# Layer-2 layer-norm statistics in phase A: taken one turn later in the Vector stream, with the GpSimd scale computation re-sequenced to match

A Trainium2 kernel in raw Bass, reviewed for correctness before it was run.

## The reference

~~~python
import numpy as np
import jax
import jax.numpy as jnp
def _softmax(x, axis=-1):
    return jax.nn.softmax(x, axis=axis)
def _gelu(x):
    return jax.nn.gelu(x, approximate=True)
def _silu(x):
    return jax.nn.silu(x)
def _sigmoid(x):
    return jax.nn.sigmoid(x)
def _layernorm(x, axis=-1, eps=1e-05):
    m = jnp.mean(x, axis=axis, keepdims=True)
    v = jnp.var(x, axis=axis, keepdims=True)
    return (x - m) / jnp.sqrt(v + eps)
def _scatter_add(tgt, idx, src, axis=0):
    return tgt.at[idx].add(src)
def _segment_sum(src, seg, n):
    return jax.ops.segment_sum(src, seg, n)
kernel_name = 'mk_adj_preln_d4_adj_r2_a4d994'
def setup_inputs(seed: int=0):
    np.random.seed(seed)
    _w = jnp.asarray
    def _rec_inputs():
        import jax
        import jax.numpy as jnp
        _gk = jax.random.key(seed)
        x = 7.22e-05 + 1 * jax.random.normal(jax.random.fold_in(_gk, 1), (16, 512, 128), jnp.float32)
        _w = (1.0 + jnp.arange(512, dtype=jnp.float32)) ** (-0.5)
        _w = _w / _w.mean()
        _pij = jnp.clip(0.00390625 * _w[:, None] * _w[None, :], 0.0, 1.0)
        _a = jax.random.uniform(jax.random.fold_in(_gk, 2), (512, 512)) < _pij
        _a = jnp.logical_or(_a, jnp.swapaxes(_a, -1, -2))
        _a = jnp.logical_or(_a, jnp.eye(512, dtype=bool))
        _af = _a.astype(jnp.float32)
        _af = _af * jax.random.uniform(jax.random.fold_in(_gk, 3), (512, 512), jnp.float32, 0.05, 0.000976562)
        adj = _af
        return (x, adj)
    x, adj = _rec_inputs()
    def _L0_gnn_setup():
        import jax, jax.numpy as jnp
        import numpy as np
        N_STEPS = 8
        SPATIAL_SCALE = 1.0
        key = jax.random.key(seed)
        ks = jax.random.split(key, 6)
        B, N, D = (32, 512, 128)
        x = jax.random.normal(ks[0], (B, N, D), dtype=jnp.float32)
        adj_mx = jax.random.uniform(ks[1], (N, N), dtype=jnp.float32) / N
        alpha_train = jnp.ones((N,), dtype=jnp.float32)
        w = jnp.eye(D, dtype=jnp.float32) + 0.01 * jax.random.normal(ks[2], (D, D), dtype=jnp.float32)
        d = jax.random.uniform(ks[3], (D,), dtype=jnp.float32)
        fc_in_w = jax.random.normal(ks[4], (D, D), dtype=jnp.float32) * (1.0 / np.sqrt(D))
        fc_in_b = jnp.zeros((D,), dtype=jnp.float32)
        return {'x': x, 'adj_mx': adj_mx, 'alpha_train': alpha_train, 'w': w, 'd': d, 'fc_in_w': fc_in_w, 'fc_in_b': fc_in_b, 'vt': 0}
    _L0_gnn_all = _L0_gnn_setup()
    _L0_gnn_in = {k: v for k, v in _L0_gnn_all.items() if k in ('alpha_train', 'w', 'd', 'fc_in_w', 'fc_in_b')}
    del _L0_gnn_all
    def _L1_gnn_setup():
        import jax, jax.numpy as jnp
        import numpy as np
        B, N, C, D = (8, 1024, 128, 128)
        NEG = -1e+16
        key = jax.random.key(seed)
        k1, k2, k3, k4, k5 = jax.random.split(key, 5)
        inputs = jax.random.normal(k1, (B, N, C), dtype=jnp.float32)
        graph = jax.random.bernoulli(k2, 0.5, (N, N)).astype(jnp.float32)
        W = jax.random.normal(k3, (C, D), dtype=jnp.float32) * (1.0 / np.sqrt(C))
        b_lin = jax.random.normal(k4, (D,), dtype=jnp.float32) * 0.02
        b = jax.random.normal(k5, (D,), dtype=jnp.float32)
        return {'inputs': inputs, 'graph': graph, 'W': W, 'b_lin': b_lin, 'b': b}
    _L1_gnn_all = _L1_gnn_setup()
    _L1_gnn_in = {k: v for k, v in _L1_gnn_all.items() if k in ('W', 'b_lin', 'b')}
    del _L1_gnn_all
    def _L2_gnn_setup():
        import jax, jax.numpy as jnp
        import numpy as np
        EPS = 1e-05
        def _batchnorm(x, gamma, beta):
            mu = jnp.mean(x, axis=0)
            var = jnp.var(x, axis=0)
            return (x - mu) * jax.lax.rsqrt(var + EPS) * gamma + beta
        key = jax.random.key(seed)
        ks = jax.random.split(key, 4)
        b, n, d, h, o = (32, 1024, 128, 256, 128)
        features = jax.random.normal(ks[0], (b, n, d), dtype=jnp.float32)
        A = jax.random.uniform(ks[1], (n, n), dtype=jnp.float32)
        lim1 = float(np.sqrt(6.0 / (d + h)))
        W1 = jax.random.uniform(ks[2], (h, d), minval=-lim1, maxval=lim1, dtype=jnp.float32)
        b1 = jnp.zeros((h,), jnp.float32)
        lim2 = float(np.sqrt(6.0 / (h + o)))
        W2 = jax.random.uniform(ks[3], (o, h), minval=-lim2, maxval=lim2, dtype=jnp.float32)
        b2 = jnp.zeros((o,), jnp.float32)
        g1 = jnp.ones((h,), jnp.float32)
        be1 = jnp.zeros((h,), jnp.float32)
        g2 = jnp.ones((o,), jnp.float32)
        be2 = jnp.zeros((o,), jnp.float32)
        return {'features': features, 'A': A, 'W1': W1, 'b1': b1, 'g1': g1, 'be1': be1, 'W2': W2, 'b2': b2, 'g2': g2, 'be2': be2}
    _L2_gnn_all = _L2_gnn_setup()
    _L2_gnn_in = {k: v for k, v in _L2_gnn_all.items() if k in ('W1', 'b1', 'g1', 'be1', 'W2', 'b2', 'g2', 'be2')}
    del _L2_gnn_all
    def _L3_gnn_setup():
        import jax, jax.numpy as jnp
        import numpy as np
        B, T, D, H = (64, 1024, 128, 128)
        MAX_SKIP = 4
        def _lstm_last(Wih, Whh, bih, bhh, xs):
            N, _, Hd = xs.shape
            bias = bih + bhh
            def step(carry, x_t):
                h, c = carry
                g = x_t @ Wih.T + h @ Whh.T + bias
                i, f, gg, o = jnp.split(g, 4, axis=-1)
                c = jax.nn.sigmoid(f) * c + jax.nn.sigmoid(i) * jnp.tanh(gg)
                h = jax.nn.sigmoid(o) * jnp.tanh(c)
                return ((h, c), None)
            init = (jnp.zeros((N, Hd), xs.dtype), jnp.zeros((N, Hd), xs.dtype))
            (h_last, _), _ = jax.lax.scan(step, init, jnp.swapaxes(xs, 0, 1))
            return h_last
        key = jax.random.key(seed)
        ks = jax.random.split(key, 8)
        s = 0.05
        x = jax.random.normal(ks[0], (B, T, D), jnp.float32)
        adj = jax.random.uniform(ks[1], (T, T), jnp.float32) / T
        Wg0 = jax.random.normal(ks[2], (D, H), jnp.float32) * s
        bg0 = jnp.zeros((H,), jnp.float32)
        Wg1 = jax.random.normal(ks[3], (H, H), jnp.float32) * s
        bg1 = jnp.zeros((H,), jnp.float32)
        Wih = jax.random.normal(ks[4], (MAX_SKIP, 4 * H, H), jnp.float32) * s
        Whh = jax.random.normal(ks[5], (MAX_SKIP, 4 * H, H), jnp.float32) * s
        bih = jax.random.normal(ks[6], (MAX_SKIP, 4 * H), jnp.float32) * s
        bhh = jax.random.normal(ks[7], (MAX_SKIP, 4 * H), jnp.float32) * s
        return dict(x=x, adj=adj, Wg0=Wg0, bg0=bg0, Wg1=Wg1, bg1=bg1, Wih=Wih, Whh=Whh, bih=bih, bhh=bhh)
    _L3_gnn_all = _L3_gnn_setup()
    _L3_gnn_in = {k: v for k, v in _L3_gnn_all.items() if k in ('Wg0', 'bg0', 'Wg1', 'bg1', 'Wih', 'Whh', 'bih', 'bhh')}
    del _L3_gnn_all
    return {'x': x, 'adj': adj, 'L0_gnn_alpha_train': _L0_gnn_in['alpha_train'], 'L0_gnn_w': _L0_gnn_in['w'], 'L0_gnn_d': _L0_gnn_in['d'], 'L0_gnn_fc_in_w': _L0_gnn_in['fc_in_w'], 'L0_gnn_fc_in_b': _L0_gnn_in['fc_in_b'], 'L1_gnn_W': _L1_gnn_in['W'], 'L1_gnn_b_lin': _L1_gnn_in['b_lin'], 'L1_gnn_b': _L1_gnn_in['b'], 'L2_gnn_W1': _L2_gnn_in['W1'], 'L2_gnn_b1': _L2_gnn_in['b1'], 'L2_gnn_g1': _L2_gnn_in['g1'], 'L2_gnn_be1': _L2_gnn_in['be1'], 'L2_gnn_W2': _L2_gnn_in['W2'], 'L2_gnn_b2': _L2_gnn_in['b2'], 'L2_gnn_g2': _L2_gnn_in['g2'], 'L2_gnn_be2': _L2_gnn_in['be2'], 'L3_gnn_Wg0': _L3_gnn_in['Wg0'], 'L3_gnn_bg0': _L3_gnn_in['bg0'], 'L3_gnn_Wg1': _L3_gnn_in['Wg1'], 'L3_gnn_bg1': _L3_gnn_in['bg1'], 'L3_gnn_Wih': _L3_gnn_in['Wih'], 'L3_gnn_Whh': _L3_gnn_in['Whh'], 'L3_gnn_bih': _L3_gnn_in['bih'], 'L3_gnn_bhh': _L3_gnn_in['bhh']}
def reference(x, adj, L0_gnn_alpha_train, L0_gnn_w, L0_gnn_d, L0_gnn_fc_in_w, L0_gnn_fc_in_b, L1_gnn_W, L1_gnn_b_lin, L1_gnn_b, L2_gnn_W1, L2_gnn_b1, L2_gnn_g1, L2_gnn_be1, L2_gnn_W2, L2_gnn_b2, L2_gnn_g2, L2_gnn_be2, L3_gnn_Wg0, L3_gnn_bg0, L3_gnn_Wg1, L3_gnn_bg1, L3_gnn_Wih, L3_gnn_Whh, L3_gnn_bih, L3_gnn_bhh):
    import jax
    import jax.numpy as jnp
    def _L0_gnn_ref(x, adj_mx, alpha_train, w, d, fc_in_w, fc_in_b, vt):
        import jax, jax.numpy as jnp
        import numpy as np
        N_STEPS = 8
        SPATIAL_SCALE = 1.0
        x0 = jax.lax.stop_gradient(x)
        h = jnp.einsum('bnd,ed->bne', x, fc_in_w) + fc_in_b
        alph = jax.nn.sigmoid(alpha_train)[:, None]
        d_clamped = jnp.clip(d, 0.0, 1.0)
        w_eff = w * d_clamped @ w.T
        dt = jnp.float32(SPATIAL_SCALE / N_STEPS)
        def euler_step(h, _):
            ax = jnp.einsum('nm,bmd->bnd', adj_mx, h)
            f = alph * 0.5 * (ax - h) + h @ w_eff - h + x0
            return (h + dt * f, None)
        h, _ = jax.lax.scan(euler_step, h, None, length=N_STEPS)
        return h
    def _L1_gnn_ref(inputs, graph, W, b_lin, b):
        import jax, jax.numpy as jnp
        import numpy as np
        B, N, C, D = (8, 1024, 128, 128)
        NEG = -1e+16
        h = jnp.einsum('bnc,cd->bnd', inputs, W) + b_lin
        scores = jnp.einsum('bnd,bmd->bnm', h, h) * graph[None, :, :]
        scores = jnp.where(scores == 0.0, NEG, scores)
        attention = jax.nn.softmax(scores, axis=2)
        return jnp.einsum('bnm,bmd->bnd', attention, h) + b
    def _L2_gnn_ref(features, A, W1, b1, g1, be1, W2, b2, g2, be2):
        import jax, jax.numpy as jnp
        import numpy as np
        EPS = 1e-05
        def _batchnorm(x, gamma, beta):
            mu = jnp.mean(x, axis=0)
            var = jnp.var(x, axis=0)
            return (x - mu) * jax.lax.rsqrt(var + EPS) * gamma + beta
        b, n, d = features.shape
        A_norm = A + jnp.eye(n, dtype=A.dtype)
        deg = jnp.sum(A_norm, axis=0) + jnp.sum(A_norm, axis=1) - jnp.diagonal(A_norm)
        dinv = jax.lax.rsqrt(deg)
        A_hat = A_norm * dinv[:, None] * dinv[None, :]
        agg = jnp.einsum('nm,bmd->bnd', A_hat, features)
        x = agg.reshape(-1, d)
        h = jax.nn.relu(_batchnorm(x @ W1.T + b1, g1, be1))
        out = h @ W2.T + b2
        out = _batchnorm(out, g2, be2)
        return out.reshape(b, n, -1)
    def _L3_gnn_ref(x, adj, Wg0, bg0, Wg1, bg1, Wih, Whh, bih, bhh):
        import jax, jax.numpy as jnp
        import numpy as np
        B, T, D, H = (64, 1024, 128, 128)
        MAX_SKIP = 4
        def _lstm_last(Wih, Whh, bih, bhh, xs):
            N, _, Hd = xs.shape
            bias = bih + bhh
            def step(carry, x_t):
                h, c = carry
                g = x_t @ Wih.T + h @ Whh.T + bias
                i, f, gg, o = jnp.split(g, 4, axis=-1)
                c = jax.nn.sigmoid(f) * c + jax.nn.sigmoid(i) * jnp.tanh(gg)
                h = jax.nn.sigmoid(o) * jnp.tanh(c)
                return ((h, c), None)
            init = (jnp.zeros((N, Hd), xs.dtype), jnp.zeros((N, Hd), xs.dtype))
            (h_last, _), _ = jax.lax.scan(step, init, jnp.swapaxes(xs, 0, 1))
            return h_last
        h = jax.nn.relu(jnp.einsum('ts,bsh->bth', adj, x @ Wg0 + bg0))
        h = jax.nn.relu(jnp.einsum('ts,bsh->bth', adj, h @ Wg1 + bg1))
        Bv, Tv, Hd = h.shape
        for p in range(1, MAX_SKIP + 1):
            nw = Tv // p
            wins = h[:, :nw * p, :].reshape(Bv * nw, p, Hd)
            last = _lstm_last(Wih[p - 1], Whh[p - 1], bih[p - 1], bhh[p - 1], wins)
            idx = jnp.arange(nw) * p + (p - 1)
            h = h.at[:, idx, :].set(last.reshape(Bv, nw, Hd))
        return h
    h = jnp.maximum(_layernorm(x, axis=-1), 0.0)
    x = x + _L0_gnn_ref(h, adj, L0_gnn_alpha_train, L0_gnn_w, L0_gnn_d, L0_gnn_fc_in_w, L0_gnn_fc_in_b, 0)
    h = jnp.maximum(_layernorm(x, axis=-1), 0.0)
    x = x + _L1_gnn_ref(h, adj, L1_gnn_W, L1_gnn_b_lin, L1_gnn_b)
    h = jnp.maximum(_layernorm(x, axis=-1), 0.0)
    x = x + _L2_gnn_ref(h, adj, L2_gnn_W1, L2_gnn_b1, L2_gnn_g1, L2_gnn_be1, L2_gnn_W2, L2_gnn_b2, L2_gnn_g2, L2_gnn_be2)
    h = jnp.maximum(_layernorm(x, axis=-1), 0.0)
    x = x + _L3_gnn_ref(h, adj, L3_gnn_Wg0, L3_gnn_bg0, L3_gnn_Wg1, L3_gnn_bg1, L3_gnn_Wih, L3_gnn_Whh, L3_gnn_bih, L3_gnn_bhh)
    return x
_drawn_inputs = setup_inputs
def setup_inputs(seed=0):
    import zlib
    import numpy as np
    out = dict(_drawn_inputs(seed))
    spreads = {'L0_gnn_alpha_train': (1.0, 0.6),
     'L0_gnn_fc_in_b': (0.0, 0.276),
     'L2_gnn_b1': (0.0, 0.8),
     'L2_gnn_g1': (1.0, 0.2),
     'L2_gnn_be1': (0.0, 0.1),
     'L2_gnn_b2': (0.0, 0.8),
     'L2_gnn_g2': (1.0, 0.2),
     'L2_gnn_be2': (0.0, 0.1),
     'L3_gnn_bg0': (0.0, 0.8),
     'L3_gnn_bg1': (0.0, 0.8)}
    factors = {'L1_gnn_b_lin': 5.153,
     'L3_gnn_Wg0': 8.0,
     'L3_gnn_Wg1': 8.0,
     'L3_gnn_Wih': 8.0,
     'L3_gnn_Whh': 8.0,
     'L3_gnn_bih': 6.133,
     'L3_gnn_bhh': 6.228}
    for name, (base, spread) in spreads.items():
        noise = np.random.default_rng([zlib.crc32(name.encode()), seed]).standard_normal(out[name].shape)
        drawn = base * np.exp(spread * noise) if base else spread * noise
        out[name] = jnp.asarray(drawn.astype(out[name].dtype))
    for name, factor in factors.items():
        out[name] = (out[name] * factor).astype(out[name].dtype)
    return out
~~~

## The kernel before

This version passed the check below.

Parts that the change does not touch are left out, as marked.

~~~python
from contextlib import ExitStack
from math import comb
import concourse.bass as bass
from concourse import mybir
from concourse.alu_op_type import AluOpType as ALU
ACT = mybir.ActivationFunctionType
AX = mybir.AxisListType
F32 = mybir.dt.float32
F32R = mybir.dt.float32r
P = 128
STEPS = 8
DT = 1.0 / STEPS
LN_EPS = 1e-5
BN_EPS = 1e-5
MASKED = -1e16
SPLIT = 3
PAIR = 2
class Split:
    def __init__(self, hi, lo):
        self.hi, self.lo = hi, lo
    def __getitem__(self, key):
        return Split(self.hi[key], self.lo[key])
    def view(self, pattern, **sizes):
        return Split(self.hi.rearrange(pattern, **sizes), self.lo.rearrange(pattern, **sizes))
def as_f32(ap):
    return ap.bitcast(F32)
def split_matmul(pe, out, w, x, start, stop, shared=False):
    pe.matmul(out, w.hi, x.hi, start=start, stop=False, skip_group_check=shared)
    pe.matmul(out, w.hi, x.lo, start=False, stop=False, skip_group_check=shared)
# ... lines 30 to 35 left out
def build(nc, x, adj, alpha, w, d, fc_w, fc_b, l1_w, l1_blin, l1_b, w1, b1, g1, be1, w2, b2, g2, be2,
          wg0, bg0, wg1, bg1, wih, whh, bih, bhh, out):
    B, N, D = x.shape
    KT = N // P
    PAIRS = B // PAIR
    HID = w1.shape[0] // P
    SKIP = wih.shape[0]
    GATES = 4
# ... lines 44 to 47 left out
    with top:
        def sb(ctx, name, shape, dt=F32):
            return ctx.enter_context(nc.sbuf_tensor(name, shape, dt))[:]
        def sb_split(ctx, name, shape):
            return Split(sb(ctx, name + "_hi", shape, F32R), sb(ctx, name + "_lo", shape, F32R))
        def sem(name):
            return top.enter_context(nc.semaphore(name))
        bank_a = [top.enter_context(nc.psum_tensor(f"bank_a{i}", [P, 512], F32))[:] for i in range(4)]
        bank_b = [top.enter_context(nc.psum_tensor(f"bank_b{i}", [P, 512], F32))[:] for i in range(4)]
        X = sb(top, "X", [P, KT, B, D])
# ... lines 58 to 77 left out
class Norm:
# ... lines 79 to 98 left out
    def statistics(self, dve, X, pair, n):
        apart(dve, self.passed)
        for t, (k, b) in enumerate(self.tiles):
            last = dve.bn_stats(self.stats[:, t, :], self.tile(X, pair, k, b))
# ... lines 103 to 110 left out
        dve.tensor_scalar(self.var[:, :], self.mv[:, :, 1], LN_EPS, None, ALU.add).then_inc(self.has_var, 1)
    def scales(self, pool, pow_half, n):
        rstd = self.of_turn(self.rstd, n)
        pool.wait_ge(self.has_var, n + 1)
        pool.tensor_tensor(rstd, self.var[:, :], pow_half[:, :], ALU.pow).then_inc(self.has_rstd, 1)
        pool.wait_ge(self.has_rstd, n + 1)
        pool.tensor_tensor(self.of_turn(self.shift, n), self.neg_mean[:, :], rstd, ALU.mult).then_inc(self.has_shift, 1)
    def normalise(self, act, X, pair, n):
        act.wait_ge(self.has_shift, n + 1)
        for t, (k, b) in enumerate(self.tiles):
            last = act.activation(self.rows[:, k, b, :], self.tile(X, pair, k, b), ACT.Identity,
                                  bias=self.of_tile(self.shift, n, t), scale=self.of_tile(self.rstd, n, t))
        last.then_inc(self.has_rows, 1)
    def normalise_dve(self, dve, X, pair, n, rows=None):
        rows = self.rows if rows is None else rows
        dve.wait_ge(self.has_shift, n + 1)
        for t, (k, b) in enumerate(self.tiles):
            last = dve.tensor_scalar(rows[:, k, b, :], self.tile(X, pair, k, b),
                                     self.of_tile(self.rstd, n, t), self.of_tile(self.shift, n, t), ALU.mult, ALU.add)
        last.then_inc(self.has_rows, 1)
def phase_a(nc, sb, sb_split, sem, passed, bank_a, bank_b, X, ident, pow_half, m_t, scratch, ln2, layer2,
# ... lines 132 to 134 left out
    with ctx:
# ... lines 136 to 144 left out
        R = sb_split(ctx, "R", [P, STEPS + 1, D])
# ... lines 146 to 160 left out
        with ExitStack() as tmp:
# ... lines 162 to 284 left out
            def _(dve):
# ... lines 286 to 343 left out
                for f in range(KT, 3 * KT):
# ... lines 345 to 349 left out
                    if f == KT + 1:
                        dve.wait_ge(x_first_in, 16 * PAIR)
                        ln0.statistics(dve, X, 0, 0)
                    if f in (KT + 2, KT + 3):
                        add_power(f - KT - 1)
# ... lines 355 to 404 left out
        has_xb, has_neg, has_mask, has_probs = sem("has_xb"), sem("has_neg"), sem("has_mask"), sem("has_probs")
        has_inv, o_filled, o_drained = sem("has_inv"), sem("out_filled"), sem("out_drained")
        A, A_BANKS, A_SPLITS = 18, 3, 10
        C, C_BANKS, C_SPLITS = 24, 4, 14
        banks_0, banks_1, bank_out = bank_a[:3], [bank_a[3]] + bank_b[:3], bank_b[3]
        SCORES, PROBS, OUT = (6, 14), (10, 19), (18, 23)
        def power_of(f):
            return (0, f) if f < 2 else ((f - 2) % 2 + 1, (f - 2) // 2)
        W_FILL, DINV_FILL, SCALED = 4, 5, 6
        with nc.Block() as block:
# ... lines 415 to 424 left out
            def _(pe):
# ... lines 426 to 464 left out
                def g_term(i, j):
                    stage = SPLIT - 1 - j
                    for b in range(PAIR):
# ... lines 468 to 474 left out
                        if stage:
                            pe.wait_ge(a_drained, A * i + f - 2 + A_BANKS + 1)
                            for k in range(KT):
                                last = split_matmul(pe, bank[:, :], g_rows[:, b, k, :], m_t[3][:, k, :], False, k == KT - 1)
                        last.then_inc(a_filled, 1)
                def g_transposes(i, j):
# ... lines 481 to 515 left out
                def out_transposes(j, b):
                    pe.wait_ge(b_drained, C * j + OUT[b] + C_BANKS + 1)
                    pe.wait_ge(o_drained, PAIR * j + b + 1)
                    transpose_tiles(bank_out, [out_t[:, k * P:(k + 1) * P] for k in range(KT)]).then_inc(o_filled, 1)
                def turn(i, zero, one):
                    j = i - 1
                    final = not zero
                    if zero:
                        x0_transposes(i)
                        m_powers(i, 0)
                    if final:
                        pe.wait_ge(a_drained, A * i + A_BANKS)
                        adj_transposes(range(0, A_BANKS))
                    if one:
                        in_transposes(j)
                    if final:
                        adj_transposes(range(A_BANKS, KT))
                    if zero:
                        m_powers(i, 1)
                    if one:
                        project(j)
                    if zero:
                        g_term(i, 2)
                    if one:
                        h_transposes(j)
                    if zero:
                        g_transposes(i, 2)
                    if one:
                        score(j, 0)
                    if zero:
                        g_term(i, 1)
                    if final:
                        weight_transposes()
                        dinv_by_column()
                    if one:
                        probs_transposes(j, 0)
                    if final:
                        adj_transposes(range(SCALED, SCALED + 2))
                    if zero:
                        g_transposes(i, 1)
                    if one:
                        score(j, 1)
                        attend(j, 0)
                    if zero:
                        g_term(i, 0)
                    if one:
                        out_transposes(j, 0)
                        probs_transposes(j, 1)
                    if final:
                        adj_transposes(range(SCALED + 2, SCALED + KT))
                    if zero:
                        g_transposes(i, 0)
                    if one:
                        attend(j, 1)
                        out_transposes(j, 1)
                turn(0, True, False)
                with pe.Fori(1, PAIRS) as i:
                    turn(i, True, True)
                turn(PAIRS, False, True)
            @block.scalar
            def _(act):
# ... lines 577 to 613 left out
                def scaled_round(ks):
                    for k in ks:
                        act.wait_ge(l_scaled, k + 1)
                        act.activation(ah_t.hi[:, k, :], g_full[:, k % 2, :], ACT.Copy, scale=dinv[:, k:k + 1]).then_inc(l_hi, 1)
                def turn(i, zero, one, ahead):
                    j = i - 1
                    final = not zero
                    if final:
                        adj_round(range(0, A_BANKS))
                    if zero:
                        power_round(i, 0)
                        power_round(i, 1)
                    if one:
                        if zero:
                            act.wait_ge(x0_lo, i + 1)
                        ln1.normalise(act, X, j, j)
                    if final:
                        adj_round(range(A_BANKS, KT))
                    if zero:
                        power_round(i, 2)
                        power_round(i, 3)
                    if one:
                        for b in range(PAIR):
                            c_round(j, b, hn_t.hi[:, b, :], ACT.Relu)
                    if zero:
                        power_round(i, 4)
                        power_round(i, 5)
                    if one:
                        project(j)
                        for b in range(PAIR):
                            c_round(j, 4 + b, hn_t.hi[:, b, :])
                    if zero:
                        g_round(i, 2)
                    if final:
                        weights_round()
                    if one:
                        exponentials(j, 0)
                    if ahead:
                        ln0.normalise(act, X, i + 1, i + 1)
                        act.wait_ge(a_filled, A * i + 6)
                        round_x0(act, i + 1)
                    if one:
                        round_probs(j, 0)
                    if zero:
                        g_round(i, 1)
                    if final:
                        scaled_round(range(0, 2))
                    if one:
                        exponentials(j, 1)
                        round_probs(j, 1)
                    if final:
                        scaled_round(range(2, KT))
                turn(0, True, False, True)
                with act.Fori(1, PAIRS - 1) as i:
                    turn(i, True, True, True)
                turn(PAIRS - 1, True, True, False)
                turn(PAIRS, False, True, False)
            @block.gpsimd
            def _(pool):
                def add_b(j):
                    pool.wait_ge(ln1.has_rows, j + 1)
                    for b in range(PAIR):
                        xs = X[:, :, bass.ds(PAIR * j + b, 1), :].rearrange("p k a d -> p k (a d)")
                        last = pool.tensor_tensor(xs, xs, b_row[:, :].unsqueeze(1).to_broadcast([P, KT, D]), ALU.add)
                    last.then_inc(has_xb, 1)
                def turn(i, one, ahead, final=False):
                    if one:
                        ln1.scales(pool, pow_half, i - 1)
                        add_b(i - 1)
                    if final:
                        pool.wait_ge(has_deg, 1)
                        pool.tensor_tensor(dinv[:, :], deg[:, :], pow_half[:, 0:KT], ALU.pow).then_inc(has_dinv, 1)
                    if ahead:
                        ln0.scales(pool, pow_half, i + 1)
                    if one:
                        ln2.scales(pool, pow_half, i - 1)
                turn(0, False, True)
                with pool.Fori(1, PAIRS - 1) as i:
                    turn(i, True, True)
                turn(PAIRS - 1, True, False)
                turn(PAIRS, True, False, True)
            @block.vector
            def _(dve):
                def power_rest(i, f):
                    dve.wait_ge(a_hi, A_SPLITS * i + f + 1)
                    q, b = power_of(f)
                    bank = banks_0[f % A_BANKS]
                    if q == 0:
                        ins = dve.scalar_tensor_tensor(x_t.lo[:, q, b, :], bank[:, :], 0.0, as_f32(x_t.hi[:, q, b, :]),
                                                       ALU.max, ALU.subtract)
                    else:
                        ins = dve.tensor_tensor(x_t.lo[:, q, b, :], bank[:, :], as_f32(x_t.hi[:, q, b, :]), ALU.subtract)
                    ins.then_inc(a_drained, 1)
                def g_full_of(i, j):
                    for b in range(PAIR):
                        f = 6 + 4 * (SPLIT - 1 - j) + b
                        dve.wait_ge(a_filled, A * i + f + 1)
                        dve.tensor_tensor(g_full[:, b, :], banks_0[f % A_BANKS][:, :], g_bias[:, j, :], ALU.add).then_inc(a_drained, 1)
                def g_rest(i, j):
                    stage = SPLIT - 1 - j
                    for b in range(PAIR):
                        f = 8 + 4 * stage + b
                        dve.wait_ge(a_hi, A_SPLITS * i + 6 + 2 * stage + b + 1)
                        flat = "p k d -> p (k d)"
                        dve.tensor_tensor(g_rows.lo[:, b, :, :].rearrange(flat), banks_0[f % A_BANKS][:, :],
                                          as_f32(g_rows.hi[:, b, :, :]).rearrange(flat), ALU.subtract).then_inc(a_drained, 1)
                def residual(i):
                    for b in range(PAIR):
                        dve.wait_ge(a_filled, A * i + 16 + b + 1)
                        xs = X[:, :, bass.ds(PAIR * i + b, 1), :].rearrange("p k a d -> p k (a d)")
                        dve.tensor_tensor(xs, banks_0[(16 + b) % A_BANKS][:, :].rearrange("p (k d) -> p k d", k=KT), xs,
                                          ALU.add).then_inc(a_drained, 1)
                def c_rest(j, f, n, hi, lo, relu=False):
                    dve.wait_ge(b_hi, C_SPLITS * j + n + 1)
                    bank = banks_1[f % C_BANKS]
                    if relu:
                        ins = dve.scalar_tensor_tensor(lo, bank[:, :], 0.0, as_f32(hi), ALU.max, ALU.subtract)
# ... lines 731 to 763 left out
                def attention_rows(j, b):
# ... lines 765 to 768 left out
                    for nt in range(KT):
                        xs = X[:, nt, bass.ds(PAIR * j + b, 1), :].rearrange("p a d -> p (a d)")
                        last = dve.scalar_tensor_tensor(xs, bank_out[:, nt * D:(nt + 1) * D], inv_sum[:, b, nt:nt + 1],
                                                        xs, ALU.mult, ALU.add)
                    last.then_inc(o_drained, 1)
                def degrees():
                    for f in range(KT):
# ... lines 776 to 778 left out
                        if f == A_BANKS - 1:
                            dve.tensor_reduce(rows_sum[:, :], adj_rows[:, :, :], AX.X, ALU.add)
                            for k in range(KT):
                                dve.tensor_tensor_reduce(diag_dinv[:, k, :], adj_rows[:, k, k * P:(k + 1) * P], ident[:, :], 1.0, 0.0,
                                                         ALU.mult, ALU.add, diag[:, k:k + 1])
                    dve.wait_ge(l_drained, KT)
                    dve.scalar_tensor_tensor(deg[:, :], rows_sum[:, :], 1.0, cols_sum[:, :], ALU.add, ALU.add).then_inc(link_l2, 1)
                    dve.wait_ge(link_l2, 1)
                    dve.tensor_tensor(deg[:, :], deg[:, :], diag[:, :], ALU.subtract).then_inc(has_deg, 1)
                def weights_rest():
                    dve.memset(ones_f, 1.0)
                    dve.wait_ge(has_dinv, 1)
                    for k in range(KT):
                        last = dve.tensor_scalar(diag_dinv[:, k, :], ident[:, :], dinv[:, k:k + 1], None, ALU.mult)
                    last.then_inc(has_diag_dinv, 1)
                    dve.wait_ge(l_hi, W_FILL + 1)
                    bank = banks_0[W_FILL % A_BANKS]
                    dve.tensor_tensor(w1_t.lo, bank[:, 0:HID * P], as_f32(w1_t.hi), ALU.subtract)
                    flat = "p a d -> p (a d)"
                    dve.tensor_tensor(w2_t.lo.rearrange(flat), bank[:, HID * P:2 * HID * P], as_f32(w2_t.hi).rearrange(flat),
                                      ALU.subtract).then_inc(l_drained, 1)
                def scaled(ks):
                    for k in ks:
                        t = g_full[:, k % 2, :]
                        if k == 0:
                            dve.wait_ge(has_dinv_row, 1)
                            dve.engine_nop().then_inc(l_drained, 1)
                        dve.wait_ge(l_filled, SCALED + k + 1)
                        dve.tensor_tensor(t, banks_0[(SCALED + k) % A_BANKS][:, :], dinv_row, ALU.mult).then_inc(l_drained, 1)
                        dve.wait_ge(l_drained, SCALED + k + 1)
                        dve.scalar_tensor_tensor(t[:, k * P:(k + 1) * P], ident[:, :], dinv[:, k:k + 1], t[:, k * P:(k + 1) * P],
                                                 ALU.mult, ALU.add).then_inc(l_scaled, 1)
                    for k in ks:
                        dve.wait_ge(l_hi, W_FILL + 1 + k + 1)
                        dve.scalar_tensor_tensor(ah_t.lo[:, k, :], g_full[:, k % 2, :], dinv[:, k:k + 1], as_f32(ah_t.hi[:, k, :]),
                                                 ALU.mult, ALU.subtract)
                def turn(i, zero, one, ahead):
                    j = i - 1
                    final = not zero
                    if one:
                        dve.wait_ge(a_drained, A * i + A_BANKS)
                        ln1.statistics(dve, X, j, j)
                    if final:
                        degrees()
                    if zero:
                        for f in range(4):
                            power_rest(i, f)
                    if one:
                        for b in range(PAIR):
                            c_rest(j, b, b, hn_t.hi[:, b, :], hn_t.lo[:, b, :], relu=True)
                    if zero:
                        for f in (4, 5):
                            power_rest(i, f)
                    if one:
                        for b in range(PAIR):
                            dve.wait_ge(b_hi, C_SPLITS * j + 2 + b + 1)
                            dve.scalar_tensor_tensor(h_t.lo[:, b, :], banks_1[2 + b][:, :], blin_col[:, 0:1],
                                                     as_f32(h_t.hi[:, b, :]), ALU.add, ALU.subtract).then_inc(b_drained, 1)
                    if zero:
                        g_full_of(i, 2)
                    if one:
                        for b in range(PAIR):
                            c_rest(j, 4 + b, 4 + b, hn_t.hi[:, b, :], hn_t.lo[:, b, :])
                    if zero:
                        g_rest(i, 2)
                    if ahead:
                        ln0.statistics(dve, X, i + 1, i + 1)
                    if final:
                        weights_rest()
                    if one:
                        softmax(j, 0)
                    if zero:
                        g_full_of(i, 1)
                    if one:
                        rest_of_probs(j, 0)
                    if final:
                        scaled(range(0, 2))
                    if zero:
                        g_rest(i, 1)
                    if one:
                        softmax(j, 1)
                        attention(j, 0)
                    if ahead:
                        rest_of_x0(dve, i + 1)
                    if zero:
                        g_full_of(i, 0)
                    if one:
                        attention_rows(j, 0)
                        rest_of_probs(j, 1)
                    if zero:
                        residual(i)
                    if final:
                        scaled(range(2, KT))
                    if one:
                        attention(j, 1)
                        attention_rows(j, 1)
                        dve.wait_ge(o_drained, PAIR * j + PAIR + 1)
                        ln2.statistics(dve, X, j, j)
                for _ in range(A_BANKS):
                    dve.engine_nop().then_inc(a_drained, 1)
                for _ in range(C_BANKS):
                    dve.engine_nop().then_inc(b_drained, 1)
                dve.engine_nop().then_inc(o_drained, 1)
                dve.wait_ge(x_in, 16 * (B - PAIR))
                turn(0, True, False, True)
                with dve.Fori(1, PAIRS - 1) as i:
                    turn(i, True, True, True)
                turn(PAIRS - 1, True, True, False)
                turn(PAIRS, False, True, False)
def phase_b(nc, sb, sb_split, sem, passed, bank_a, bank_b, X, pow_half, ah_t, Y2, bn2, ln2, layer2,
            B, N, D, KT, PAIRS, HID):
    w1_t, w2_t, agg_t = layer2["w1_t"], layer2["w2_t"], layer2["agg_t"]
    b1_col, g1_col, be1_col, out_cols = layer2["b1_col"], layer2["g1_col"], layer2["be1_col"], layer2["out_cols"]
    ctx = ExitStack()
    with ctx:
        Y1 = sb(ctx, "Y1", [P, HID, B, N])
        bn1 = sb(ctx, "bn1", [P, HID, 2])
        stats1 = sb(ctx, "stats1", [P, HID, B, 6])
        stats2 = sb(ctx, "stats2", [P, B, 6])
        mv = sb(ctx, "mv", [P, 3, 2])
        bn_var = sb(ctx, "bn_var", [P, 4])
        bn_rstd = sb(ctx, "bn_rstd", [P, 4])
        with ExitStack() as tmp:
            rows = sb(tmp, "rows2", [P, KT, PAIR, D])
            f_in = sb_split(tmp, "f_in", [P, 2, KT, PAIR, D])
            f_hi, f_lo = sem("f2_hi"), sem("f2_lo")
            agg_filled, agg_hi, agg_drained = sem("agg_filled"), sem("agg_hi"), sem("agg_drained")
            y_filled, y_read, y_stats = sem("y_filled"), sem("y_read"), sem("y_stats")
            has_mv, has_bvar, has_brstd, has_bn, bn_link = sem("bn_mv"), sem("bn_var_s"), sem("bn_rstd_s"), sem("bn_done"), sem("bn_link")
            Y = PAIR * HID
            def columns(dve, turn, first, mvs, stats, scale_shift, gamma, beta, n):
                for a in range(n):
                    last = dve.bn_aggr(mvs[:, a, :], stats[a])
                last.then_inc(has_mv, 1)
                dve.wait_ge(has_mv, turn)
                dve.tensor_scalar(bn_var[:, first:first + n], mvs[:, :, 1], BN_EPS, None, ALU.add).then_inc(has_bvar, 1)
                dve.wait_ge(has_brstd, turn)
                dve.tensor_tensor(scale_shift[:, :, 0], gamma, bn_rstd[:, first:first + n], ALU.mult).then_inc(bn_link, 1)
                dve.wait_ge(bn_link, 2 * turn - 1)
                dve.tensor_tensor(scale_shift[:, :, 1], mvs[:, :, 0], scale_shift[:, :, 0], ALU.mult).then_inc(bn_link, 1)
                dve.wait_ge(bn_link, 2 * turn)
                dve.tensor_tensor(scale_shift[:, :, 1], beta, scale_shift[:, :, 1], ALU.subtract).then_inc(has_bn, 1)
            with nc.Block() as block:
                @block.tensor
                def _(pe):
# ... lines 924 to 940 left out
                    product(0)
                    with pe.Fori(1, PAIRS // 2) as t:
                        for s in range(2):
                            conv(2 * t + s, s)
                            product(2 * t + s - 1)
                    product(PAIRS - 1)
                @block.scalar
                def _(act):
                    def split_f(i, s):
                        act.wait_ge(ln2.has_rows, i + 1)
                        act.activation(f_in.hi[:, s, :, :, :], rows[:, :, :, :], ACT.Relu).then_inc(f_hi, 1)
                    def turn(i, s, ahead):
                        for b in range(PAIR):
                            act.wait_ge(agg_filled, PAIR * i + b + 1)
                            act.activation(agg_t.hi[:, b, :], bank_a[PAIR * s + b][:, :], ACT.Copy).then_inc(agg_hi, 1)
                        if ahead:
                            split_f(i + 2, s)
                        for b in range(PAIR):
# ... lines 959 to 964 left out
                    split_f(1, 1)
                    with act.Fori(0, PAIRS // 2 - 1) as t:
                        for s in range(2):
                            turn(2 * t + s, s, True)
                    for s in range(2):
                        turn(PAIRS - 2 + s, s, False)
                @block.gpsimd
                def _(pool):
                    pool.wait_ge(has_bvar, 1)
                    pool.tensor_tensor(bn_rstd[:, 0:HID], bn_var[:, 0:HID], pow_half[:, 0:HID], ALU.pow).then_inc(has_brstd, 1)
                @block.vector
                def _(dve):
# ... lines 977 to 981 left out
                    def normalise(i):
                        wait_some(dve, f_lo, i)
                        ln2.normalise_dve(dve, X, i, i, rows)
                    def turn(i, s, ahead, further):
                        for b in range(PAIR):
                            dve.wait_ge(agg_hi, PAIR * i + b + 1)
                            dve.tensor_tensor(agg_t.lo[:, b, :], bank_a[PAIR * s + b][:, :], as_f32(agg_t.hi[:, b, :]),
                                              ALU.subtract).then_inc(agg_drained, 1)
                        if ahead:
                            split_f(i + 2, s)
                        if further:
# ... lines 993 to 1002 left out
                    normalise(2)
                    with dve.Fori(0, PAIRS // 2 - 2) as t:
                        for s in range(2):
                            turn(2 * t + s, s, True, True)
                    for i in range(PAIRS - 4, PAIRS):
                        turn(i, i % 2, i + 2 < PAIRS, i + 3 < PAIRS)
                    dve.wait_ge(y_stats, Y * PAIRS)
                    columns(dve, 1, 0, mv[:, 0:HID, :], [stats1[:, a, :, :].rearrange("p b s -> p (b s)") for a in range(HID)],
                            bn1, g1_col[:, :], be1_col[:, :], HID)
        with ExitStack() as tmp:
            RING = 4
            AHEAD = 2
# ... lines 1015 to 1021 left out
            with nc.Block() as block:
                @block.tensor
                def _(pe):
# ... lines 1025 to 1031 left out
                    for s in range(RING):
                        product(s, s)
                    with pe.Fori(1, B // RING) as t:
                        for s in range(RING):
                            product(RING * t + s, s)
                @block.scalar
                def _(act):
# ... lines 1039 to 1045 left out
                    for j in range(AHEAD):
                        norm(j)
                    with act.Fori(0, B // RING - 1) as t:
                        for s in range(RING):
                            norm(RING * t + s + AHEAD)
# ... lines 1051 to 1057 left out
                def _(pool):
                    with pool.Fori(0, B // RING) as t:
                        for s in range(RING):
                            j = RING * t + s
                            pool.wait_ge(z_hi_1, j + 1)
                            pool.tensor_tensor(z[s].lo[:, 1, :], hidden(j, 1), as_f32(z[s].hi[:, 1, :]), ALU.subtract).then_inc(z_lo_1, 1)
                    pool.wait_ge(has_bvar, 2)
                    pool.tensor_tensor(bn_rstd[:, 2:3], bn_var[:, 2:3], pow_half[:, 0:1], ALU.pow).then_inc(has_brstd, 1)
                @block.vector
                def _(dve):
# ... lines 1068 to 1082 left out
                    LAG = 2
                    for s in range(RING):
                        split_z(s, s)
                        if s >= LAG:
                            product_stats(s - LAG)
                    with dve.Fori(1, B // RING) as t:
                        for s in range(RING):
                            split_z(RING * t + s, s)
                            product_stats(RING * t + s - LAG)
                    for j in range(B - LAG, B):
                        product_stats(j)
                    dve.wait_ge(y_stats, Y * PAIRS + B)
                    columns(dve, 2, 2, mv[:, 2:3, :], [stats2[:, :, :].rearrange("p b s -> p (b s)")],
                            bn2[:, :].unsqueeze(1), out_cols[:, 1:2], out_cols[:, 2:3], 1)
def phase_c(nc, sb, sb_split, sem, passed, bank_a, bank_b, X, ident, pow_half, at, Y2, bn2,
            wg0, bg0, wg1, bg1, wih, whh, bih, bhh, out_rows, B, N, D, KT, PAIRS, SKIP, GATES):
    STREAMS = 2
    GROUPS = PAIRS // STREAMS
    INPUT, FORGET, CELL, OUTPUT = range(GATES)
    UNITS = [(1, 0, 0, 1), (1, 0, 1, 2)] + [(p, t, 0, PAIR) for p in range(2, SKIP + 1) for t in range(p)]
    gates_of = lambda t: (INPUT, CELL, OUTPUT) if t == 0 else (INPUT, CELL, FORGET, OUTPUT)
    before = [sum(len(gates_of(u[1])) for u in UNITS[:n]) for n in range(len(UNITS) + 1)]
    READS = before[-1]
    CONV = 8
    AGG_0, ROWS, AGG_1, FEATURES = 0, 2, 4, 6
    HI_FIRST = 3
    NORMALISE_AT, SPLIT_AT = 2, 4
    wrapped = ExitStack()
    with wrapped as ctx:
# ... lines 1112 to 1118 left out
        with ExitStack() as tmp:
# ... lines 1120 to 1127 left out
            LOADS = 6 + 2 * SKIP
            RING = 4
            y_norm = sb(tmp, "y_norm", [P, RING, N])
            with nc.Block() as block:
# ... lines 1132 to 1144 left out
                W = 2 * SKIP - 1
# ... lines 1146 to 1148 left out
                def _(pe):
                    with pe.Fori(0, B // RING) as t:
                        for r in range(RING):
                            pe.wait_ge(has_y, RING * t + r + 1)
# ... lines 1153 to 1164 left out
                def _(act):
                    with act.Fori(0, B // RING) as t:
                        for r in range(RING):
                            act.wait_ge(x2_done, RING * t + r + 1)
# ... lines 1169 to 1177 left out
                def _(dve):
                    for _ in range(RING):
                        dve.engine_nop().then_inc(x2_done, 1)
                    with dve.Fori(0, B // RING) as t:
                        for r in range(RING):
                            dve.wait_ge(y_filled, RING * t + r + 1)
# ... lines 1184 to 1241 left out
        UN = len(UNITS)
        ORDER = [(s, n) for s in streams for n in range(2)] + [(s, n) for n in range(2, UN) for s in streams]
# ... lines 1244 to 1247 left out
        with nc.Block() as block:
            @block.scalar
            def _(act):
# ... lines 1251 to 1261 left out
                def lstm_step(s, u, n):
# ... lines 1263 to 1273 left out
                    act.activation(s.tc[:, 0:width], s.c[:, 0:width], ACT.Tanh).then_inc(s.has_tc, 1)
                def turn(u, ahead):
                    for s in streams:
                        relu(s, u, 0, s.h1.hi[:, :, :, :].rearrange("p b k d -> p b (k d)"))
# ... lines 1278 to 1282 left out
                    for s, n in ORDER:
                        if (s, n) == ORDER[1]:
                            relu(s1, u, 1, s1.h.hi)
                        lstm_step(s, u, n)
                        if ahead and n == NORMALISE_AT:
                            s.ln.normalise(act, X, STREAMS * (u + 1) + s.number, u + 1)
                        if ahead and n == SPLIT_AT:
                            split_input(s, u + 1)
                    if ahead:
                        for s in streams:
                            agg(s, u + 1, AGG_0, 0)
# ... lines 1294 to 1301 left out
            def _(pool):
                def lstm_product(s, u, n):
                    width = columns(UNITS[n])[0] * columns(UNITS[n])[1]
                    pool.wait_ge(s.gates_read, READS * u + before[n] + 2)
                    pool.tensor_tensor(s.gates[:, CELL, 0:width], s.gates[:, INPUT, 0:width], s.gates[:, CELL, 0:width],
                                       ALU.mult).then_inc(s.added, 1)
                def turn(u, ahead):
                    if ahead:
                        for s in streams:
# ... lines 1311 to 1320 left out
            def _(pe):
# ... lines 1322 to 1345 left out
                def lstm_product(s, u, n, gates, out, w, x, start):
# ... lines 1347 to 1351 left out
                    for g in gates[:HI_FIRST]:
                        pe.matmul(out(g), w(g).hi, x.lo, start=False, stop=True).then_inc(s.gates_full, 1)
                    for g in gates[HI_FIRST:]:
                        split_matmul(pe, out(g), w(g), x, start, True).then_inc(s.gates_full, 1)
# ... lines 1356 to 1378 left out
                def out_rows_of(s, u):
                    pe.wait_ge(s.has_h_full, u + 1)
                    for b in range(PAIR):
# ... lines 1382 to 1384 left out
                        last.then_inc(s.out_filled, 1)
                def turn(u, ahead):
                    for s in streams:
                        by_rows(s, u)
# ... lines 1389 to 1416 left out
            def _(dve):
# ... lines 1418 to 1471 left out
                def x3(s, u):
                    for b in range(PAIR):
                        dve.wait_ge(s.out_filled, PAIR * u + b + 1)
                        xs = X[:, :, bass.ds(PAIR * pair_of(s, u) + b, 1), :].rearrange("p k a d -> p k (a d)")
                        dve.tensor_tensor(xs, s.banks[b][:, :].rearrange("p (k d) -> p k d", k=KT), xs, ALU.add).then_inc(s.x_done, 1)
                def turn(u, ahead):
                    for s in streams:
                        with_bias(s, u, ROWS, bias0[:, :, :].rearrange("p k d -> p (k d)"))
# ... lines 1480 to 1532 left out
_INS = ['x', 'adj', 'L0_gnn_alpha_train', 'L0_gnn_w', 'L0_gnn_d', 'L0_gnn_fc_in_w', 'L0_gnn_fc_in_b',
# ... lines 1534 to 1536 left out
_OUTS = [((16, 512, 128), 'float32')]
def kernel(**inputs):
# ... lines 1539 to 1544 left out
    for name in _INS:
        a = _np.ascontiguousarray(inputs[name])
        arrays[f"in_{name}_dram"] = a
        args.append(nc.dram_tensor(f"in_{name}_dram", a.shape, _mybir.dt.from_np(a.dtype), kind="ExternalInput").ap())
    for i, (shape, dtype) in enumerate(_OUTS):
        dt = _mybir.dt.from_np(_np.dtype(dtype))
        args.append(nc.dram_tensor(f"out_{i}_dram", shape, dt, kind="ExternalOutput").ap())
# ... lines 1552 to 1556 left out
~~~

## The change

At the end of each phase-A turn the Vector engine waited for its own last attention rows and at once took the layer-2 norm statistics of that pair, on the critical tail of the turn. The change moves those statistics to the middle of the following turn, after the next pair's layer-0 statistics, where the rows have long landed and the Vector stream has slack. GpSimd computes the layer-2 scales for pair `i - 2` in the same place. The last turn still handles its own pair at its end, and turn 1 is peeled off both loops because it has no pair two turns back.

~~~diff
--- before.py
+++ after.py
@@ -675,24 +675,27 @@
                     for b in range(PAIR):
                         xs = X[:, :, bass.ds(PAIR * j + b, 1), :].rearrange("p k a d -> p k (a d)")
                         last = pool.tensor_tensor(xs, xs, b_row[:, :].unsqueeze(1).to_broadcast([P, KT, D]), ALU.add)
                     last.then_inc(has_xb, 1)
-                def turn(i, one, ahead, final=False):
+                def turn(i, one, two, ahead, final=False):
                     if one:
                         ln1.scales(pool, pow_half, i - 1)
                         add_b(i - 1)
                     if final:
                         pool.wait_ge(has_deg, 1)
                         pool.tensor_tensor(dinv[:, :], deg[:, :], pow_half[:, 0:KT], ALU.pow).then_inc(has_dinv, 1)
                     if ahead:
                         ln0.scales(pool, pow_half, i + 1)
-                    if one:
+                    if two:
+                        ln2.scales(pool, pow_half, i - 2)
+                    if final:
                         ln2.scales(pool, pow_half, i - 1)
-                turn(0, False, True)
-                with pool.Fori(1, PAIRS - 1) as i:
-                    turn(i, True, True)
-                turn(PAIRS - 1, True, False)
-                turn(PAIRS, True, False, True)
+                turn(0, False, False, True)
+                turn(1, True, False, True)
+                with pool.Fori(2, PAIRS - 1) as i:
+                    turn(i, True, True, True)
+                turn(PAIRS - 1, True, True, False)
+                turn(PAIRS, True, True, False, True)
             @block.vector
             def _(dve):
                 def power_rest(i, f):
                     dve.wait_ge(a_hi, A_SPLITS * i + f + 1)
@@ -811,9 +814,9 @@
                     for k in ks:
                         dve.wait_ge(l_hi, W_FILL + 1 + k + 1)
                         dve.scalar_tensor_tensor(ah_t.lo[:, k, :], g_full[:, k % 2, :], dinv[:, k:k + 1], as_f32(ah_t.hi[:, k, :]),
                                                  ALU.mult, ALU.subtract)
-                def turn(i, zero, one, ahead):
+                def turn(i, zero, one, ahead, two):
                     j = i - 1
                     final = not zero
                     if one:
                         dve.wait_ge(a_drained, A * i + A_BANKS)
@@ -842,8 +845,11 @@
                     if zero:
                         g_rest(i, 2)
                     if ahead:
                         ln0.statistics(dve, X, i + 1, i + 1)
+                    if two:
+                        dve.wait_ge(o_drained, PAIR * j + 1)
+                        ln2.statistics(dve, X, j - 1, j - 1)
                     if final:
                         weights_rest()
                     if one:
                         softmax(j, 0)
@@ -871,21 +877,23 @@
                         scaled(range(2, KT))
                     if one:
                         attention(j, 1)
                         attention_rows(j, 1)
+                    if final:
                         dve.wait_ge(o_drained, PAIR * j + PAIR + 1)
                         ln2.statistics(dve, X, j, j)
                 for _ in range(A_BANKS):
                     dve.engine_nop().then_inc(a_drained, 1)
                 for _ in range(C_BANKS):
                     dve.engine_nop().then_inc(b_drained, 1)
                 dve.engine_nop().then_inc(o_drained, 1)
                 dve.wait_ge(x_in, 16 * (B - PAIR))
-                turn(0, True, False, True)
-                with dve.Fori(1, PAIRS - 1) as i:
-                    turn(i, True, True, True)
-                turn(PAIRS - 1, True, True, False)
-                turn(PAIRS, False, True, False)
+                turn(0, True, False, True, False)
+                turn(1, True, True, True, False)
+                with dve.Fori(2, PAIRS - 1) as i:
+                    turn(i, True, True, True, True)
+                turn(PAIRS - 1, True, True, False, True)
+                turn(PAIRS, False, True, False, True)
 def phase_b(nc, sb, sb_split, sem, passed, bank_a, bank_b, X, pow_half, ah_t, Y2, bn2, ln2, layer2,
             B, N, D, KT, PAIRS, HID):
     w1_t, w2_t, agg_t = layer2["w1_t"], layer2["w2_t"], layer2["agg_t"]
     b1_col, g1_col, be1_col, out_cols = layer2["b1_col"], layer2["g1_col"], layer2["be1_col"], layer2["out_cols"]
~~~

## The check

The check is the build for the chip, then a run in the instruction-level simulator with its race detector on. The run must end, and the outputs must be finite and agree with the reference within bounds. The ways it can end:

A. it passes
B. a data race: two accesses to the same memory (SBUF, PSUM or DRAM) that nothing orders, a PSUM bank conflict among them
C. a semaphore race: a wait that different increments can meet, or an increment or clear that is not ordered with a wait and can change what the wait sees
D. deadlock or hang: instructions wait on each other for ever, whether the build finds the cycle, the simulator stops, or the run times out
E. NaN or inf turns up in an output or on the way
F. wrong values: finite, but they differ from the reference by more than the check allows
G. a read of memory that was never written or still holds another tile's data, or an access out of bounds
H. the build refuses the kernel: no space, an operand or instruction that the hardware rules do not allow, or a check of the builder such as low-precision accumulation
I. the chip stops the program with an error

## The review, before the run

`PAIRS` is 8. Only the Vector and GpSimd streams of phase A change; the arithmetic does not.

**Coverage of pairs.** On Vector, `two` is true for turns 2 to 8 and calls `ln2.statistics(dve, X, j - 1, j - 1)` for pairs 0 to 6. The `final` branch adds pair 7. GpSimd runs `ln2.scales(pool, pow_half, i - 2)` for 0 to 6, then `i - 1 = 7`. Each norm sees n = 0..7 once and in order, so `has_var`, `has_rstd` and `has_shift` reach the values their waits name. The ln0 and ln1 calls keep their n: peeled turn 1 gives ln1 n=0 and ln0 n=2, and `Fori(2, PAIRS - 1)` covers turns 2 to 6.

**X of the deferred pair.** `attention_rows` wrote pair j-1 in the previous turn. `o_drained` starts at 1 from the nop and gains 2 per pair, so after pair j-1 it is `2*(j-1) + 2 + 1 = 2j + 1`. The new wait, `dve.wait_ge(o_drained, PAIR * j + 1)`, asks for exactly that. Nothing else touches pair j-1 in this turn: `add_b` and ln1 use pair j, `residual` uses pair i, and ln0 uses pair i+1. Pair 7 keeps the old wait, `PAIR * j + PAIR + 1`.

**The wait removed from the turn's end.** It also ordered Vector against itself. The next turn first waits on `a_drained`, which covers `residual` but not the later `attention_rows(j, 1)`. Before the new `o_drained` wait, Vector touches ln1 and ln0 statistics, `x_t.lo`, `hn_t.lo`, `h_t.lo`, `g_full` and `g_rows.lo`, and in the final turn the buffers of `degrees()`. The pending rows touch X pair j-1 (in the new turn's numbering), `bank_out` and `inv_sum`. These are disjoint. `softmax(j, 0)` and the following probability code come after the new wait, so rewriting `inv_sum` is still ordered. PE reuses `bank_out` behind its own `o_drained` wait.

**var and neg_mean of ln2.** Each is used as one buffer, written by Vector and read by GpSimd. Statistics of n = i-2 must follow scales of n = i-3, which GpSimd issues at the end of turn i-1. The wait inside `statistics` is not shown. Even without it, GpSimd then runs `ln1.scales(i - 1)`, ACT's normalise waits for that `has_shift`, PE transposes the rows, and Vector's `c_rest` waits on `b_hi` before reaching the `two` block. In the final turn the second statistics come much later. ln2 and ln1 statistics were back to back before, so sharing var between norms is unlikely.

**Deadlock.** Vector order is ln1, then degrees in the final turn, then ln0, ln2(i-2), then `weights_rest`. GpSimd order is ln1, `add_b`, dinv, ln0, ln2(i-2). In turn 8 `has_deg` is raised before Vector needs ln2 progress, and dinv is issued before GpSimd waits for ln2, so `weights_rest` can get `has_dinv`. The last `scales(7)` waits for the statistics of pair 7, which follow Vector's attention rows of that pair. No cycle.

**Indices and build.** In the loops i starts at 2, so `i - 2` and `PAIR * (j - 1)` start at 0. Turn 1 now has j = 0 as a Python integer; shown waits become 1 or more and static slices already occur in turns 0 and 7. A hidden plain wait of 0 in `softmax`, or register pressure from the extra j-1 addresses, cannot be excluded.

**Phase B.** It reads ln2 through `ln2.normalise_dve`, which waits `has_shift >= n + 1`; all eight arrive.

Least trust: the hidden body of `Norm.statistics` in its new place after ln0, and the hidden waits in `softmax` with static j = 0.

A 90%, B 3%, C 1%, D 2%, E 0.5%, F 1%, G 0.5%, H 1.5%, I 0.5%.

Forecast: A

## The result

The version failed with a data race.

~~~text
RaceCondition: Single-core race (core 0)
WRITE(ln2_neg_mean) without proper synchronization with prior op READ(ln2_neg_mean) which is Pool instruction #71, but this WRITE is only synchronized with Pool instructions through #69.
Prior Instruction I-2023 :  PL TensorTensor wait:S[ln2_has_rstd]>=7 out=[dt.float32@ln2_shift_set+48:[[64, 128], [1, 8]]] in=[dt.float32@ln2_neg_mean_set:[[8, 128], [1, 8]], dt.float32@ln2_rstd_set+48:[[64, 128], [1, 8]]] op=AluOpType.mult  update:S[ln2_has_shift]++1
Current Instruction I-3244 : DVE TensorScalarPtr wait:S[ln2_has_mv]>=8 out=[dt.float32@ln2_neg_mean_set:[[8, 128], [1, 8]]] in=[dt.float32@ln2_mv_set:[[16, 128], [2, 8]], -1] op0=AluOpType.mult reverse0=False op1=AluOpType.bypass reverse1=False apply_transpose=False is_tensor_scalar_addr=False is_scalar_tensor_tensor=False is_tensor_tensor_scan=False negate_second_output=False 
~~~

## The repair

A later version passed the same check. Against the failing version:

~~~diff
--- before.py
+++ after.py
@@ -874,18 +874,19 @@
                     if zero:
                         residual(i)
                     if final:
                         scaled(range(2, KT))
                     if one:
                         attention(j, 1)
                         attention_rows(j, 1)
                     if final:
                         dve.wait_ge(o_drained, PAIR * j + PAIR + 1)
+                        dve.wait_ge(ln2.has_shift, j)
                         ln2.statistics(dve, X, j, j)
                 for _ in range(A_BANKS):
                     dve.engine_nop().then_inc(a_drained, 1)
                 for _ in range(C_BANKS):
                     dve.engine_nop().then_inc(b_drained, 1)
                 dve.engine_nop().then_inc(o_drained, 1)
                 dve.wait_ge(x_in, 16 * (B - PAIR))
                 turn(0, True, False, True, False)
                 turn(1, True, True, True, False)
~~~

## Why

The race is a write-after-read on `ln2.neg_mean`. The Vector engine writes it in `statistics`, and GpSimd reads it in the last instruction of `scales`: `pool.tensor_tensor(self.of_turn(self.shift, n), self.neg_mean[:, :], rstd, ALU.mult)`.

The message identifies both trips.
- The read waits for `S[ln2_has_rstd]>=7`. In `pool.wait_ge(self.has_rstd, n + 1)` that is n = 6. The output offset `ln2_shift_set+48` with eight columns per turn also gives 6.
- The write waits for `S[ln2_has_mv]>=8`, the eighth statistics call, n = 7.
- `ln2_rstd_set` and `ln2_shift_set` have a row of 64, one slot per turn. `ln2_neg_mean_set` has a row of 8, so every turn rewrites the same bytes.

Both calls belong to turn `PAIRS` = 8, where `two` and `final` are both true. Vector's order there, among these steps, is `degrees()`, then `ln2.statistics(dve, X, j - 1, j - 1)` for pair 6, `weights_rest()`, the attention work, and `ln2.statistics(dve, X, j, j)` for pair 7. GpSimd's order is ln1 scales, `add_b`, the `dinv` power, `ln2.scales(pool, pow_half, i - 2)` for pair 6, and `ln2.scales(pool, pow_half, i - 1)` for pair 7.

The last thing that Vector is shown to learn from GpSimd in this turn is `dve.wait_ge(has_dinv, 1)`. The `dinv` power stands before the scales of pair 6. After it come the `pow` and the multiply of pair 6, so the gap between #69 and #71 fits `dinv`, `pow`, multiply. The rule by which the tool numbers instructions is not shown. No instruction after the multiply can carry the order either, because the scales of pair 7 wait for `has_var` from the very statistics in question. The wait before them, `dve.wait_ge(o_drained, PAIR * j + PAIR + 1)`, is met by Vector's own increments.

In the old version the scales of pair 6 ended turn 7, before the ln1 scales and `dinv` of turn 8. The `has_dinv` wait therefore covered them. Moving them behind `dinv` removed that cover.

In turns 3 to 8 the mid-turn statistics of pair i - 2 follow the scales of pair i - 3, which ended GpSimd's previous turn. The ln1 scales of the current turn come after those, and their result reaches Vector through ACT, PE and `c_rest`. The repaired version leaves these mid-turn calls unchanged and passes.

The repair adds one line, `dve.wait_ge(ln2.has_shift, j)`, with j = 7. The multiply carries `.then_inc(self.has_shift, 1)`, so the value 7 means that the multiply of n = 6 has completed. The read then precedes the write. This is a real cure: it waits on the increment of the reading instruction itself. It cannot stall for ever: Vector has by then passed `dve.wait_ge(has_dinv, 1)`, and the scales of pair 6, next in GpSimd's order after `dinv`, need only the statistics of pair 6, which are earlier in Vector's own order.

The same line also orders the rewrite of `var`, which the `pow` of pair 6 reads. By the lines shown that pair was uncovered too, but the run stopped at `neg_mean`, so no run reports it. The peeled turn 1, the new loop bounds and the mid-turn `o_drained` wait have nothing to do with the fault.

## On a chip

Nothing in the program would hold the write back on a chip: the Trainium skill, in "Trainium Architecture — The Big Picture", says that engines run in parallel and that unsynchronised access to shared memory is a real hazard. If Vector won, the shift of pair 6 would be built from the mean of pair 7. By the code, Vector has two attention rounds and four `scaled` steps (`KT` is 4) to do while GpSimd needs two small instructions, so the bad order is unlikely in practice; no chip run is shown.

## The review in hindsight

The review found the right hazard and the right buffer: "var and neg_mean of ln2. Each is used as one buffer, written by Vector and read by GpSimd." It then traced the ordering chain for the mid-turn call.

The step that failed is "In the final turn the second statistics come much later." That sentence takes distance in Vector's stream for an order. No semaphore was named for it, although the steady-turn case had been closed with a named chain.

The chain does not carry over. It rests on the earlier scales ending the previous GpSimd turn, ahead of the current ln1 scales. In turn 8 the scales of pair 6 and the statistics of pair 7 share a turn, and nothing on GpSimd follows the former that could signal before the latter.

The review's own deadlock paragraph held what was needed: "GpSimd order is ln1, `add_b`, dinv, ln0, ln2(i-2)." With `has_dinv` as Vector's last shown wait on GpSimd, the scales of pair 6 lie beyond it.

"Least trust" named the hidden body of `Norm.statistics`, but "in its new place after ln0". That is the mid-turn call, not the second call of the final turn. A wait hidden in that body could have closed the gap, but this was left open rather than shown.

## What to carry to other kernels

When a stage is delayed by one turn, the last turn may run it twice, as here, once for the delayed item and once for its own. Check a single-buffered hand-over between those two calls separately from the steady loop.
For each rewrite, name the semaphore that the reading instruction itself raises and the wait that covers it; where a later instruction's signal is to stand in for it, check that its completion implies that the read is done. Much work in between is not an order.
Moving a reader behind an instruction whose signal used to cover it removes that cover, even when no wait is edited.
